# A change to a kernel

A Trainium2 kernel in raw Bass. Each change is traced through the code before it is run; then its result is given, and at the end why.

## The inputs

From the reference program:

~~~python
kernel_name = 'mk_gnn_preln_d4_gnn_r32_41ba97'
~~~

The reference program's inputs, by name, type and shape:

~~~text
x: float32 [3125, 128]
src: int32 [103125]
dst: int32 [103125]
edge_attr_64: float32 [103125, 64]
edge_type_100: int32 [103125]
L0_gnn_msg_w1: float32 [192, 128]
L0_gnn_msg_b1: float32 [128]
L0_gnn_msg_w2: float32 [128, 128]
L0_gnn_msg_b2: float32 [128]
L0_gnn_upd_w1: float32 [256, 128]
L0_gnn_upd_b1: float32 [128]
L0_gnn_upd_w2: float32 [128, 128]
L0_gnn_upd_b2: float32 [128]
L1_gnn_W: float32 [128, 128]
L1_gnn_attn: float32 [256]
L1_gnn_rel_emb: float32 [100, 1]
L2_gnn_W: float32 [128, 128]
L2_gnn_b: float32 [128]
L3_gnn_W_self: float32 [128, 128]
L3_gnn_b_self: float32 [128]
L3_gnn_W_neigh: float32 [128, 128]
L3_gnn_b_neigh: float32 [128]
~~~

## The kernel

This version passes the check below. Parts that the changes do not touch are left out, as marked.

~~~python
from contextlib import ExitStack
import concourse.bass as bass
# ... lines 3 to 8 stand in the diff
AX = mybir.AxisListType
ds = bass.ds
P = 128
D = 128
N = 3125
NT = -(-N // P)
NP = NT * P
NR = N - (NT - 1) * P
ED = 64
E = 103125
EC = -(-E // P)
ER = E - (P - 1) * EC
NREL = 100
BINS = NT * NT
ROW = 68
CH = 13
# ... lines 25 to 38 stand in the diff
    def __call__(self, ins):
        ins.then_inc(self.sem, 1)
        self.count += 1
        self.eng.wait_ge(self.sem, self.count if self.i is None else self.i * self.per + self.count)
# ... lines 43 to 48 left out
        self.count = self.base + total * self.per
        return done
def build(nc, x, src, dst, ea, et, w1, b1, w2, b2, u1, c1, u2, c2,
          W1, attn, rel, W2, bb2, Ws, bs, Wn, bn, out):
    sortd = nc.dram_tensor("sorted_rows", [TT * P, ROW], F32, kind=INTERNAL).ap()
    ar = nc.dram_tensor("count_matrices", [(NT + 1) * P * NT, 2 * P], F32, kind=INTERNAL).ap()
# ... lines 55 to 57 left out
    with ExitStack() as top:
        def tsb(name, shape, dt=F32):
            return top.enter_context(nc.sbuf_tensor(name, shape, dt))
        def sem(name):
            return top.enter_context(nc.semaphore(name))
        X = tsb("X", [P, NT, D])
        H = tsb("H", [P, NT, D])
        HT = tsb("HT", [P, NP])
        ident = tsb("ident", [P, P])
        iota128 = tsb("iota128", [P, P])
        stats = tsb("stats", [P, NT, 6])
        mv = tsb("mv", [P, NT, 2])
        rstd = tsb("rstd", [P, NT])
        nbias = tsb("nbias", [P, NT])
        eps = tsb("eps", [P, 1])
        ones = tsb("ones", [P, P])
        DEG = tsb("DEG", [P, NT])
        wl = {}
        for name in ("w1a", "w2", "u1a", "u1b", "u2", "W1", "W2", "WsT", "WnT"):
            wl[name] = tsb("sb_" + name, [P, P])
        w1b = tsb("sb_w1b", [ED, D])
        brow = {}
# ... lines 80 to 83 left out
        def msb(name, shape, dt=F32):
            return mid.enter_context(nc.sbuf_tensor(name, shape, dt))
        table = msb("table", [P, 4, TCOL])
# ... lines 87 to 136 stand in the diff
                def _(dve):
                    for c, (a, b) in enumerate(CUTS[0::2]):
                        nc.vector.tensor_copy(AGT[:, a:b], num[:, 2 * c, 0:b - a])
                @block.scalar
                def _(act):
                    for c, (a, b) in enumerate(CUTS[1::2]):
                        nc.scalar.activation(AGT[:, a:b], num[:, 2 * c + 1, 0:b - a], ACT.Copy)
        with ExitStack() as ctx:
            wraw = [ctx.enter_context(nc.sbuf_tensor("wraw%d" % k, [P, P], F32)) for k in range(2)]
            tp = ctx.enter_context(nc.psum_tensor("ld_tp", [P, 2, BANK], F32))
            s_ld = sem("loads")
            s_ms = sem("memsets")
            s_x = sem("x_padding")
            s_id = sem("identity")
            s_t = sem("w_transposed")
# ... lines 152 to 166 left out
            def _(pool):
                nc.gpsimd.iota(iota128[:], pattern=[[1, P]], base=0, channel_multiplier=0,
                               allow_small_or_imprecise_dtypes=True)
                nc.gpsimd.memset(ident[:], 0.0).then_inc(s_ms, 1)
                pool.wait_ge(s_ms, 1)
                nc.gpsimd.affine_select(out=ident[:], in_=ident[:], compare_op=ALU.not_equal, fill=1.0, base=0,
                                        pattern=[[-1, P]], channel_multiplier=1).then_inc(s_id, 1)
            @block.vector
            def _(dve):
                nc.vector.memset(X[:], 0.0).then_inc(s_x, 1)
# ... lines 177 to 179 left out
                for k, name in enumerate(("WsT", "WnT")):
                    dve.wait_ge(s_t, k + 1)
                    nc.vector.tensor_copy(wl[name][:], tp[:, k, 0:P])
            @block.tensor
            def _(pe):
                pe.wait_ge(s_id, 1)
# ... lines 186 to 192 stand in the diff
            raw = sb("raw", [P, 3, EC], I32)
            hi = sb("hi", [P, 2, EC], I32)
            lo = sb("lo", [P, 3, EC])
            tile = sb("tile", [P, 2, EC])
# ... lines 197 to 205 left out
            with ExitStack() as ctx:
                SUB = 62
                ohd = ctx.enter_context(nc.sbuf_tensor("ohd", [P, 2, SUB, NT], F16))
                ohs = ctx.enter_context(nc.sbuf_tensor("ohs", [P, 2, SUB, NT], F16))
# ... lines 210 to 212 left out
                cnt = ctx.enter_context(nc.sbuf_tensor("cnt", [NT, 8, NT], F32))
                cnti = ctx.enter_context(nc.sbuf_tensor("cnti", [NT, 2, NT], I32))
# ... lines 215 to 251 left out
                def _(act):
                    act.wait_ge(s_z, 2)
                    z = G * 2
                    sv = sortd.rearrange("(n p k) w -> n p (k w)", p=P, k=z)
                    with act.Fori(0, TT // z) as n:
                        act.dma_start(sv[ds(n, 1)].squeeze(0), zrow[:].rearrange("p k w -> p (k w)")).then_inc(s_zd, 16)
                    act.wait_ge(s_zd, 16 * (TT // z))
# ... lines 259 to 283 left out
                def _(dve):
# ... lines 285 to 296 left out
                    for n in range(EC // SUB):
# ... lines 298 to 304 left out
                        ins.then_inc(s_oh, 1)
                    dve.wait_ge(s_mm, EC // SUB)
                    link(nc.vector.tensor_copy(cnt[:, 0:2, :], hist[:, :, 0:NT]))
                    link(nc.vector.tensor_tensor(cnt[:, 2, :], cnt[:, 0, :], cnt[:, 1, :], ALU.add))
                    link(nc.vector.tensor_scalar(cnt[:, 2, :], cnt[:, 2, :], float(P - 1), float(P), ALU.add, ALU.max))
                    link(nc.vector.tensor_copy(cnti[:, 0, :], cnt[:, 2, :]))
# ... lines 311 to 322 stand in the diff
                        for j in range(TCOL):
                            link(nc.vector.tensor_scalar(junk[:], incb[:], kidx[:, k, j:j + 1], None, ALU.is_le,
                                                         ALU.add, accum_out=table[:, k, j:j + 1]))
                    link(nc.vector.tensor_tensor(table[:, 0, :], table[:, 0, :], table[:, 1, :], ALU.is_equal))
# ... lines 327 to 341 left out
                def _(pe):
                    for n in range(EC // SUB):
                        pe.wait_ge(s_oh, n + 1)
                        for c in range(SUB):
                            a = n * SUB + c
                            last = nc.tensor.matmul(hist[:, a % 2, 0:NT], ohs[:, n % 2, c, :], ohd[:, n % 2, c, :],
# ... lines 348 to 361 left out
                def _(pe):
                    for k in range(4):
                        last = nc.tensor.transpose(tp[:, k, :], table[:, k, :], ident[:])
                    last.then_inc(s_t, 1)
                @block.vector
                def _(dve):
                    dve.wait_ge(s_t, 1)
                    nc.vector.tensor_copy(tT[:], tp[:]).then_inc(s_c, 1)
                    dve.wait_ge(s_b, 80)
                    nc.vector.tensor_copy(tilei[:], tf[:])
# ... lines 372 to 380 left out
            with ExitStack() as ctx:
                rows = ctx.enter_context(nc.sbuf_tensor("rows", [P, 2, CH, ROW], F32))
# ... lines 383 to 406 left out
                    def load(i, h, first):
                        if not first:
                            sp.wait_ge(s_sc[h], i * (16 * CH))
                        c0 = (i * 2 + h) * CH
                        sp.dma_start(rows[0:P - 1, h, :, 0:ED],
                                     ea[0:(P - 1) * EC, :].rearrange("(p c) d -> p c d", c=EC)[:, ds(c0, CH), :]).then_inc(s_row[h], 16)
# ... lines 413 to 514 left out
                def _(pool):
                    def step(i):
                        for h in range(2):
# ... lines 518 to 520 left out
                            for c in range(CH):
                                pool.wait_ge(s_int, i * (2 * CH) + h * CH + c + 1)
                                pool.sem_inc(s_go, 1)
                                pool.indirect_dma_start(
                                    sortd, bass.IndirectOffsetOnAxis(ap=posi[:, h, c:c + 1], axis=0),
                                    rows[:, h, c, :], None).then_inc(s_sc[h], 16)
                    step(0)
                    with pool.Fori(1, NCH // 2) as i:
                        step(i)
                    for h in range(2):
                        pool.wait_ge(s_sc[h], 16 * CH * (NCH // 2))
# ... lines 532 to 711 stand in the diff
            AG = ctx.enter_context(nc.sbuf_tensor("AG", [P, NP], F32))
            Y2 = ctx.enter_context(nc.sbuf_tensor("Y2", [P, 2, BANK], F32))
            c02 = ctx.enter_context(nc.sbuf_tensor("c02", [P, 1], F32))
            tp = ctx.enter_context(nc.psum_tensor("u_tp", [P, 2, BANK], F32))
            tr = ctx.enter_context(nc.psum_tensor("u_tr", [1, 2, BANK], F32))
            mm = ctx.enter_context(nc.psum_tensor("u_mm", [P, 2, BANK], F32))
            po = ctx.enter_context(nc.psum_tensor("u_po", [P, 2, BANK], F32))
            s_t = sem("u_transposed")
            s_tc = sem("u_transposed_copied")
            s_a = sem("u_aggregate")
            s_ac = sem("u_aggregate_copied")
            s_h = sem("u_hidden")
            s_y = sem("u_hidden_02")
            s_hc = sem("u_hidden_done")
            s_o = sem("u_out")
            s_x = sem("u_x")
            s_c = sem("u_bias_02")
# ... lines 729 to 731 left out
            def _(pe):
                def turn(c):
# ... lines 734 to 748 left out
                def hidden(c):
                    a, b = CUTS[c]
                    nc.tensor.matmul(mm[:, 1, 0:b - a], wl["u1a"][:], HT[:, a:b], start=True, stop=False)
                    pe.wait_ge(s_ac, c + 1)
                    nc.tensor.matmul(mm[:, 1, 0:b - a], wl["u1b"][:], AG[:, a:b], start=False, stop=True).then_inc(s_h, 1)
# ... lines 754 to 769 left out
            def _(act):
                nc.scalar.activation(c02[:], c1col[:], ACT.Copy, scale=0.2).then_inc(s_c, 1)
                act.wait_ge(s_c, 1)
                for c, (a, b) in enumerate(CUTS):
# ... lines 774 to 776 left out
                    nc.scalar.activation(Y2[:, c % 2, 0:b - a], mm[:, 1, 0:b - a], ACT.Identity, scale=0.2,
                                         bias=c02[:, 0:1]).then_inc(s_y, 1)
            @block.vector
            def _(dve):
                def copy(c):
                    a, b = CUTS[c]
                    dve.wait_ge(s_t, c + 1)
                    nc.vector.tensor_copy(ST[:, a:b], tp[:, c % 2, 0:b - a])
                    nc.vector.tensor_copy(OD[:, a:b], tr[:, c % 2, 0:b - a]).then_inc(s_tc, 1)
                copy(0)
                for c, (a, b) in enumerate(CUTS):
                    if c + 1 < NC:
                        copy(c + 1)
                    dve.wait_ge(s_y, c + 1)
                    nc.vector.scalar_tensor_tensor(ST[:, a:b], mm[:, 1, 0:b - a], c1col[:, 0:1], Y2[:, c % 2, 0:b - a],
                                                   ALU.add, ALU.max).then_inc(s_hc, 1)
                    for t in range(a // P, b // P):
# ... lines 794 to 800 stand in the diff
            ss = lay.enter_context(nc.sbuf_tensor("ss", [P, 3, NT], F32))
            sd = lay.enter_context(nc.sbuf_tensor("sd", [P, NT], F32))
            mn = lay.enter_context(nc.sbuf_tensor("mn", [P, 2], F32))
            MX = lay.enter_context(nc.sbuf_tensor("MX", [P, NP], F32))
            DG = lay.enter_context(nc.sbuf_tensor("DG", [P, NP], F32))
            with ExitStack() as ctx:
                WT = ctx.enter_context(nc.sbuf_tensor("WT", [P, P], F32))
                at = ctx.enter_context(nc.sbuf_tensor("at", [P, 2], F32))
                wa = ctx.enter_context(nc.sbuf_tensor("wa", [P, 2], F32))
                m1 = ctx.enter_context(nc.sbuf_tensor("m1", [P, 1], F32))
                m2 = ctx.enter_context(nc.sbuf_tensor("m2", [1, 1], F32))
                tp = ctx.enter_context(nc.psum_tensor("s_tp", [P, BANK], F32))
                pw = ctx.enter_context(nc.psum_tensor("s_pw", [P, BANK], F32))
                pss = ctx.enter_context(nc.psum_tensor("s_pss", [P, BANK // 2, 2], F32))
                pt = ctx.enter_context(nc.psum_tensor("s_pt", [1, BANK], F32))
                pb = ctx.enter_context(nc.psum_tensor("s_pb", [P, BANK], F32))
# ... lines 817 to 819 left out
                s_ch = sem("a_chain")
                block = ctx.enter_context(nc.Block())
                @block.sync
                def _(sp):
                    with nc.allow_non_contiguous_dma(reason="the attention vector as two columns"):
                        sp.dma_start(at[:], attn.rearrange("(a d) -> d a", a=2)).then_inc(s_ld, 16)
                    sp.wait_ge(s_ld, 16)
# ... lines 827 to 871 left out
                    def load(s, h):
                        a, b = HALF[h]
                        sp.dma_start(ab[:, a:b, :], arv[ds(s, 1), :, a:b, 0:P].squeeze(0)).then_inc(s_ld[h], 16)
# ... lines 875 to 896 left out
                def _(pool):
                    def step(s, first):
                        for h, (a, b) in enumerate(HALF):
                            pool.wait_ge(s_ld[h], s * 16 + 16)
                            if not first:
                                pool.wait_ge(s_dg, s * 2 + h - 1)
                            nc.gpsimd.tensor_tensor(DGv[:, a:b, :], DGv[:, a:b, :], ab[:, a:b, :], ALU.add).then_inc(s_dg, 1)
                    step(0, True)
                    with pool.Fori(1, NT) as s:
                        step(s, False)
# ... lines 907 to 955 left out
                def _(sp):
                    sp.wait_ge(s_mc, 1)
                    sp.dma_start(nodes_row.rearrange("a (t p) -> (a t) p", p=P), dT[:]).then_inc(s_b, 16)
                    sp.wait_ge(s_b, 16)
                    sp.dma_start(RB[:].rearrange("p a n -> p (a n)"),
                                 nodes_row.rearrange("a n -> (a n)").partition_broadcast(P)).then_inc(s_b, 16)
                    sp.wait_ge(s_b, 32)
# ... lines 963 to 992 left out
                    def load(s, h):
                        a, b = HALF[h]
                        sp.dma_start(arb[:, a:b, :, :].rearrange("p q a d -> p (q a d)"),
                                     arv[ds(s, 1), :, a:b, :].squeeze(0).rearrange("p q c -> p (q c)")).then_inc(s_ld[h], 16)
# ... lines 997 to 1044 left out
                    def step(s, first):
                        for h, (a, b) in enumerate(HALF):
                            pool.wait_ge(s_ax, s * 2 + h + 1)
                            if not first:
                                pool.wait_ge(s_dn, s * 2 + h - 1)
                            nc.gpsimd.tensor_tensor(MXv[:, a:b, :], MXv[:, a:b, :], tmp2[:, a:b, :], ALU.add).then_inc(s_dn, 1)
# ... lines 1051 to 1073 left out
            with ExitStack() as ctx:
# ... lines 1075 to 1078 left out
                s_ch = sem("q_chain")
                s_o = sem("q_out")
                s_x = sem("q_x")
                block = ctx.enter_context(nc.Block())
                @block.tensor
                def _(pe):
                    for t in range(NT):
                        last = nc.tensor.matmul(pden[:, t:t + 1], MX[:, t * P:(t + 1) * P], ones[:, 0:1], start=True, stop=True)
                    last.then_inc(s_d, 1)
                    for t in range(NT):
                        if t >= 2:
                            pe.wait_ge(s_x, t - 1)
                        nc.tensor.matmul(po[:, t % 2, 0:D], DG[:, t * P:(t + 1) * P], wl["W1"][:], start=True, stop=True).then_inc(s_o, 1)
                @block.vector
                def _(dve):
                    link = Chain(dve, s_ch)
                    dve.wait_ge(s_d, 1)
                    link(nc.vector.tensor_scalar(rden[:], pden[:, 0:NT], 1e-30, None, ALU.max))
                    link(nc.vector.reciprocal(rden[:], rden[:]))
                    for t in range(NT):
# ... lines 1099 to 1105 stand in the diff
                ab = ctx.enter_context(nc.sbuf_tensor("ab" + tag, [P, R, NT, P], F32))
                hw = ctx.enter_context(nc.sbuf_tensor("hw" + tag, [P, R, D], F32))
                num = ctx.enter_context(nc.psum_tensor("num" + tag, [P, len(CUTS), BANK], F32))
                s_ld = [sem("g_load%d_" % r + tag) for r in range(R)]
                s_w = sem("g_stationary" + tag)
# ... lines 1111 to 1113 left out
                with nc.Block() as block:
                    @block.sync
                    def _(sp):
                        def load(s, r):
                            sp.dma_start(ab[:, r, :, :], arv[ds(s, 1), :, :, 0:P].squeeze(0)).then_inc(s_ld[r], 16)
# ... lines 1119 to 1154 left out
        with ExitStack() as lay:
# ... lines 1156 to 1164 left out
                def _(dve):
                    link = Chain(dve, s_ch)
                    link(nc.vector.tensor_scalar(dinv[:, 2, :], DEG[:], 1.0, None, ALU.add))
                    link(nc.vector.reciprocal(dinv[:, 1, :], dinv[:, 2, :]))
                    dve.wait_ge(s_a, 1)
                    nc.vector.reciprocal(dinv[:, 0, :], dinv[:, 2, :])
                @block.scalar
                def _(act):
                    act.wait_ge(s_ch, 2)
                    nc.scalar.activation(dinv[:, 2, :], dinv[:, 2, :], ACT.Sqrt).then_inc(s_a, 1)
                @block.sync
                def _(sp):
                    sp.dma_start(bbc[:], bb2.partition_broadcast(P)).then_inc(s_l, 16)
                    sp.wait_ge(s_l, 16)
            gather_product("2", dinv[:, 0, :], AGT)
            with ExitStack() as ctx:
# ... lines 1181 to 1194 left out
                def _(pe):
                    for t in range(NT):
                        if t >= 2:
                            pe.wait_ge(s_z, t - 1)
                        nc.tensor.matmul(pb[:, t % 2, 0:D], HT[:, t * P:(t + 1) * P], wl["W2"][:], start=True, stop=True)
                        nc.tensor.matmul(pa[:, t % 2, 0:D], AGT[:, t * P:(t + 1) * P], wl["W2"][:], start=True,
                                         stop=True).then_inc(s_p, 1)
                @block.scalar
                def _(act):
                    for t in range(NT):
# ... lines 1205 to 1207 left out
                        nc.scalar.activation(Y[:, t % 2, :], pb[:, t % 2, 0:D], ACT.Copy, scale=dinv[:, 1, t:t + 1]).then_inc(s_y, 1)
# ... lines 1209 to 1211 left out
                def _(dve):
                    link = Chain(dve, s_ch)
                    for t in range(NT):
                        dve.wait_ge(s_y, t + 1)
                        nc.vector.scalar_tensor_tensor(Z[:, t, :], pa[:, t % 2, 0:D], dinv[:, 0, t:t + 1], Y[:, t % 2, :],
                                                       ALU.mult, ALU.add).then_inc(s_z, 1)
# ... lines 1218 to 1221 left out
                    link(nc.vector.scalar_tensor_tensor(Q[:], Q[:], 2.0, Q[:], ALU.add, ALU.mult))
                    link(nc.vector.tensor_tensor(Z[:], Z[:], Q[:], ALU.mult))
                    link(nc.vector.tensor_scalar(Q[:], Q[:], 2.0, None, ALU.add))
# ... lines 1225 to 1231 stand in the diff
                Z = ctx.enter_context(nc.sbuf_tensor("Z3", [P, 2, D], F32))
                rdeg = ctx.enter_context(nc.sbuf_tensor("rdeg", [P, NT], F32))
                pa = ctx.enter_context(nc.psum_tensor("pa3", [P, 2, BANK], F32))
                pb = ctx.enter_context(nc.psum_tensor("pb3", [P, 2, BANK], F32))
                s_ch = sem("f_chain")
                s_r = sem("f_degree")
                s_p = sem("f_products")
                s_y = sem("f_neighbours")
                s_z = sem("f_sum")
                s_x = sem("f_x")
# ... lines 1242 to 1253 left out
                def _(act):
                    act.wait_ge(s_r, 1)
                    for t in range(NT):
                        act.wait_ge(s_p, t + 1)
                        if t >= 2:
                            act.wait_ge(s_z, t - 1)
                        nc.scalar.activation(Y[:, t % 2, :], pb[:, t % 2, 0:D], ACT.Copy, scale=rdeg[:, t:t + 1]).then_inc(s_y, 1)
# ... lines 1261 to 1298 left out
~~~

## The check

Each version is built for the chip and then run in the instruction-level simulator with its race detector on. The run must end, and the outputs must be finite and agree with the reference within bounds. A version can fail by a data race, a semaphore race, a deadlock, NaN or inf, wrong values, a read of memory that it has not written, or a refusal by the build. The simulator fills memory that was never written with NaN and refuses most reads of bytes that still belong to an earlier tile.

## Change 1, to the kernel above

~~~diff
--- before.py
+++ after.py
@@ -3,6 +3,7 @@
 from concourse import mybir
 F32 = mybir.dt.float32
 F16 = mybir.dt.float16
+BF16 = mybir.dt.bfloat16
 I32 = mybir.dt.int32
 ALU = mybir.AluOpType
 ACT = mybir.ActivationFunctionType
@@ -25,14 +26,17 @@
 NCH = EC // CH
 assert EC % (2 * CH) == 0
 G = 4
-STEPS = -(-(EC + BINS) // G)
-TT = STEPS * G
+RING = 4
+LOOPS = -(-(EC + BINS + NT * (G - 1)) // (G * RING))
+TT = LOOPS * RING * G
 TCOL = -(-TT // P)
 DUMMY = NT * P * NT
 EPS = 1e-5
 BANK = 512
 CUTS = [(a, min(a + BANK, NP)) for a in range(0, NP, BANK)]
 INTERNAL = "Internal"
+def back(i, k, n):
+    return (i + (k - n) // RING if (k - n) // RING else i), (k - n) % RING
 class Chain:
     def __init__(self, eng, sem):
         self.eng, self.sem, self.count, self.i, self.per = eng, sem, 0, None, 0
@@ -87,50 +91,47 @@
         tilei = msb("tilei", [1, 3, TT], I32)
         keep = msb("keep", [P, TT])
         S = msb("S", [P, NT + 1, D + 1])
-        def layernorm(tag, weights=None):
+        s_ln = {name: sem("ln_" + name) for name in ("stats", "root", "h", "turned", "copied", "chain")}
+        NQ = -(-NT // 4)
+        def layernorm(r):
             with ExitStack() as ctx:
-                tp = ctx.enter_context(nc.psum_tensor("ln_tp" + tag, [P, 2, BANK], F32))
-                s_st = sem("ln_stats" + tag)
-                s_var = sem("ln_var" + tag)
-                s_h = sem("ln_h" + tag)
-                s_t = sem("ln_t" + tag)
-                s_c = sem("ln_c" + tag)
-                s_ch = sem("ln_chain" + tag)
+                tp = ctx.enter_context(nc.psum_tensor("ln_tp%d" % r, [P, 2, BANK], F32))
                 block = ctx.enter_context(nc.Block())
                 @block.vector
                 def _(dve):
-                    link = Chain(dve, s_ch)
+                    link = Chain(dve, s_ln["chain"])
+                    link.count = 2 * r
                     for t in range(NT):
                         last = nc.vector.bn_stats(stats[:, t, :], X[:, t, :])
                     link(last)
                     for t in range(NT):
                         last = nc.vector.bn_aggr(mv[:, t, :], stats[:, t, :])
-                    last.then_inc(s_st, 1)
-                    dve.wait_ge(s_var, 1)
+                    last.then_inc(s_ln["stats"], 1)
+                    dve.wait_ge(s_ln["root"], r + 1)
                     link(nc.vector.reciprocal(rstd[:], rstd[:]))
                     nc.vector.scalar_tensor_tensor(nbias[:], mv[:, :, 0], -1.0, rstd[:],
-                                                   ALU.mult, ALU.mult).then_inc(s_st, 1)
-                    for g in range(0, NT, 4):
-                        k = min(4, NT - g)
-                        dve.wait_ge(s_t, g // 4 + 1)
-                        nc.vector.tensor_copy(HT[:, g * P:(g + k) * P], tp[:, g // 4 % 2, 0:k * P]).then_inc(s_c, 1)
+                                                   ALU.mult, ALU.mult).then_inc(s_ln["stats"], 1)
+                    for g in range(NQ):
+                        k = min(4, NT - 4 * g)
+                        dve.wait_ge(s_ln["turned"], r * NQ + g + 1)
+                        nc.vector.tensor_copy(HT[:, 4 * g * P:(4 * g + k) * P], tp[:, g % 2, 0:k * P]).then_inc(s_ln["copied"], 1)
                 @block.scalar
                 def _(act):
-                    act.wait_ge(s_st, 1)
-                    nc.scalar.activation(rstd[:], mv[:, :, 1], ACT.Sqrt, bias=eps[:, 0:1]).then_inc(s_var, 1)
-                    act.wait_ge(s_st, 2)
+                    act.wait_ge(s_ln["stats"], 2 * r + 1)
+                    nc.scalar.activation(rstd[:], mv[:, :, 1], ACT.Sqrt, bias=eps[:, 0:1]).then_inc(s_ln["root"], 1)
+                    act.wait_ge(s_ln["stats"], 2 * r + 2)
                     for t in range(NT):
                         nc.scalar.activation(H[:, t, :], X[:, t, :], ACT.Relu, bias=nbias[:, t:t + 1],
-                                             scale=rstd[:, t:t + 1]).then_inc(s_h, 1)
+                                             scale=rstd[:, t:t + 1]).then_inc(s_ln["h"], 1)
                 @block.tensor
                 def _(pe):
                     for t in range(NT):
-                        pe.wait_ge(s_h, t + 1)
+                        pe.wait_ge(s_ln["h"], r * NT + t + 1)
                         if t % 4 == 0 and t >= 8:
-                            pe.wait_ge(s_c, t // 4 - 1)
+                            pe.wait_ge(s_ln["copied"], r * NQ + t // 4 - 1)
                         last = nc.tensor.transpose(tp[:, t // 4 % 2, (t % 4) * P:(t % 4 + 1) * P], H[:, t, :], ident[:])
                         if t % 4 == 3 or t == NT - 1:
-                            last.then_inc(s_t, 1)
+                            last.then_inc(s_ln["turned"], 1)
         def evacuate(tag, num, AGT):
             with nc.Block() as block:
                 @block.vector
@@ -186,7 +187,7 @@
                 pe.wait_ge(s_ld, 16 * 19)
                 for k in range(2):
                     nc.tensor.transpose(tp[:, k, 0:P], wraw[k][:], ident[:]).then_inc(s_t, 1)
-        layernorm("0")
+        layernorm(0)
         with ExitStack() as srt:
             def sb(name, shape, dt=F32):
                 return srt.enter_context(nc.sbuf_tensor(name, shape, dt))
@@ -311,12 +312,16 @@
                     link(nc.vector.tensor_single_scalar(cnti[:, 1, :], cnti[:, 0, :], 7, ALU.logical_shift_right))
                     link(nc.vector.tensor_copy(cnt[:, 2, :], cnti[:, 1, :]))
                     link(nc.vector.tensor_tensor_scan(cnt[:, 3, :], ones[0:NT, 0:NT], cnt[:, 2, :], 0.0, ALU.mult, ALU.add))
-                    nc.vector.tensor_copy(cnt[:, 7, 0:1], cnt[:, 3, NT - 1:NT]).then_inc(s_rt, 1)
+                    link(nc.vector.tensor_scalar(cnt[:, 7, 2:3], cnt[:, 3, NT - 1:NT], float(G - 1), None, ALU.add))
+                    link(nc.vector.tensor_copy(cnti[:, 0, 0:1], cnt[:, 7, 2:3]))
+                    link(nc.vector.tensor_single_scalar(cnti[:, 1, 0:1], cnti[:, 0, 0:1], -G, ALU.bitwise_and))
+                    nc.vector.tensor_copy(cnt[:, 7, 0:1], cnti[:, 1, 0:1]).then_inc(s_rt, 1)
                     dve.wait_ge(s_pre, 1)
                     link(nc.vector.tensor_copy(cnt[:, 7, 1:2], pre[:, 0:1]))
                     link(nc.vector.tensor_scalar(cnt[:, 6, :], cnt[:, 3, :], cnt[:, 7, 1:2], None, ALU.add))
                     link(nc.vector.tensor_tensor(cnt[:, 3, :], cnt[:, 6, :], cnt[:, 2, :], ALU.subtract))
                     link(nc.vector.tensor_scalar(cnt[:, 4, :], cnt[:, 3, :], float(P), None, ALU.mult))
+                    link(nc.vector.tensor_tensor(cnt[:, 6, NT - 1:NT], cnt[:, 7, 0:1], cnt[:, 7, 1:2], ALU.add))
                     nc.vector.tensor_tensor(cnt[:, 5, :], cnt[:, 4, :], cnt[:, 0, :], ALU.add).then_inc(s_st, 1)
                     dve.wait_ge(s_bo, 80)
                     for k in range(3):
@@ -532,180 +537,259 @@
         with ExitStack() as ctx:
             def sb(name, shape, dt=F32):
                 return ctx.enter_context(nc.sbuf_tensor(name, shape, dt))
-            NB = 2
-            PN = sb("PN", [P, NT + 1, D])
-            rt = sb("rt", [P, NB, G, ROW])
-            mov = sb("mov", [P, 4, 3 * P + 1])
-            ohs = sb("ohs_e", [P, 4, P])
-            eT = sb("eT", [ED, 4, P])
-            dT = sb("dT", [P, 4, P])
-            y02 = sb("y02", [P, 4, P])
-            acc = sb("acc", [P, 4, 2 * P])
-            pq = ctx.enter_context(nc.psum_tensor("pq", [P, 2, 4, P], F32))
-            px = ctx.enter_context(nc.psum_tensor("px", [P, 2, BANK], F32))
-            pm = ctx.enter_context(nc.psum_tensor("pm", [P, 2, BANK], F32))
+            def pb(name, shape, dt=F32):
+                return ctx.enter_context(nc.psum_tensor(name, shape, dt))
+            PN = sb("PN", [P, NT + 1, 3, D], BF16)
+            pr = sb("pr", [P, 2, 2, D])
+            iota16 = sb("iota16", [P, P], BF16)
+            ident16 = sb("ident16", [P, P], BF16)
+            rt = sb("rt", [P, RING, G, ROW])
+            ohd = sb("ohd_e", [P, RING, G, P], BF16)
+            ohw = sb("ohw_e", [P, RING, G, P])
+            ohs = sb("ohs_e", [P, RING, G, P])
+            ohs16 = sb("ohs16_e", [P, RING, G, P], BF16)
+            dT = sb("dT", [P, 2, G, P], BF16)
+            eT = sb("eT", [ED, 2, G, P])
+            y02 = sb("y02", [P, 2, G, P])
+            hid = sb("hid", [P, 2, G, D + 1])
+            acc = sb("acc", [P, G, 2 * P])
+            pdt = pb("pdt", [P, 2 * G, P], BF16)
+            pet = pb("pet", [P, G, P])
+            px = pb("px", [P, 2, G, P])
+            pm = pb("pm", [P, 2, 2, 2 * P])
+            ps = pb("ps", [P, 2, BANK])
             s_pn = sem("e_pn")
             s_pc = sem("e_pn_copied")
-            s_rt = [sem("e_rows_a"), sem("e_rows_b")]
-            s_oh = sem("e_onehots")
-            s_tp = sem("e_transposed")
-            s_tc = sem("e_transposes_copied")
+            s_pr = sem("e_pn_parts")
+            s_k = sem("e_constants")
+            s_rt = [sem("e_rows%d" % r) for r in range(RING)]
+            s_od = sem("e_dst_onehots")
+            s_os = sem("e_src_onehots")
+            s_o16 = sem("e_src_onehots16")
+            s_td = sem("e_dst_turned")
+            s_te = sem("e_features_turned")
+            s_cd = sem("e_dst_copied")
+            s_ce = sem("e_features_copied")
             s_x = sem("e_hidden")
             s_y = sem("e_hidden_02")
             s_g = sem("e_leaky")
-            s_m = sem("e_products")
+            s_m = sem("e_pair_products")
             s_acc = sem("e_accumulated")
-            s_w = [sem("e_written%d" % k) for k in range(4)]
-            s_one = sem("e_ones")
-            s_sa = sem("e_sums")
+            s_sp = sem("e_group_sums")
+            s_sa = sem("e_sums_added")
+            s_w = [sem("e_written%d" % k) for k in range(G)]
+            s_ro = sem("e_rows_out")
+            s_go = sem("e_pool_passed")
             block = ctx.enter_context(nc.Block())
-            assert STEPS % NB == 0
-            LOOPS = STEPS // NB
-            K = NB * G
             sv = sortd.rearrange("(n j p) w -> n p j w", p=P, j=G)
+            GROUPS = LOOPS * RING
             @block.sync
             def _(sp):
-                def load(n, b):
-                    sp.dma_start(rt[:, b, :, :], sv[ds(n, 1)].squeeze(0)).then_inc(s_rt[b], 16)
-                def step(i, last):
-                    for k in range(K):
-                        n = i * K + k
-                        row = nc.sync.value_load(tilei[0:1, 2, ds(n, 1)], min_val=0, max_val=DUMMY + 3)
-                        sp.wait_ge(s_acc, n + 1)
-                        sp.dma_start(ar[ds(row, P, NT), :], acc[:, k % 4, :]).then_inc(s_w[k % 4], 16)
-                        if k % G == G - 1 and not last:
-                            load(i * NB + NB + k // G, k // G)
-                for b in range(NB):
-                    load(b, b)
+                def load(n, r):
+                    sp.dma_start(rt[:, r, :, :], sv[ds(n, 1)].squeeze(0)).then_inc(s_rt[r], 16)
+                def step(i, k, more):
+                    n = i * RING + k
+                    rows = [nc.sync.value_load(tilei[0:1, 2, ds(n * G + j, 1)], min_val=0, max_val=DUMMY + 3) for j in range(G)]
+                    for j in range(G):
+                        sp.wait_ge(s_acc, n * G + j + 1)
+                        sp.dma_start(ar[ds(rows[j], P, NT), :], acc[:, j, :]).then_inc(s_w[j], 16)
+                    if more:
+                        sp.wait_ge(s_ro, n + 1)
+                        load(n + RING, k)
+                for r in range(RING):
+                    load(r, r)
                 with sp.Fori(0, LOOPS - 1) as i:
-                    step(i, False)
-                step(LOOPS - 1, True)
-                for k in range(4):
-                    sp.wait_ge(s_w[k], 16 * TT // 4)
+                    for k in range(RING):
+                        step(i, k, True)
+                for k in range(RING):
+                    step(LOOPS - 1, k, False)
+                for k in range(G):
+                    sp.wait_ge(s_w[k], 16 * TT // G)
+            @block.gpsimd
+            def _(pool):
+                def step(i, k, first):
+                    n = i * RING + k
+                    pool.wait_ge(s_rt[k], i * 16 + 16)
+                    if not first:
+                        pool.wait_ge(s_m, 2 * (n - RING) + 2)
+                        pool.wait_ge(s_o16, n - RING + 1)
+                    pool.sem_inc(s_go, 1)
+                    for j in range(G):
+                        last = nc.gpsimd.tensor_scalar(ohs[:, k, j, :], iota128[:], rt[:, k, j, ED + 1:ED + 2], None, ALU.is_equal)
+                    last.then_inc(s_os, 1)
+                    pool.wait_ge(s_os, n + 1)
+                    pool.sem_inc(s_ro, 1)
+                for k in range(RING):
+                    step(0, k, True)
+                with pool.Fori(1, LOOPS) as i:
+                    for k in range(RING):
+                        step(i, k, False)
             @block.scalar
             def _(act):
-                def step(i, first):
-                    for k in range(K):
-                        n = i * K + k
-                        act.wait_ge(s_tp, n + 1)
-                        if not (first and k < 4):
-                            act.wait_ge(s_x, n - 3)
-                        nc.scalar.activation(dT[:, k % 4, :], pq[:, k % 2, 0, :], ACT.Copy)
-                        nc.scalar.activation(eT[:, k % 4, :], pq[0:ED, k % 2, 1, :], ACT.Copy).then_inc(s_tc, 1)
-                        if first and k == 0:
-                            continue
-                        half(i, k - 1)
-                def half(i, k):
-                    n = i * K + k
+                def copies(i, k, first):
+                    n = i * RING + k
+                    if not (first and k < 2):
+                        act.wait_ge(s_x, n - 1)
+                    act.wait_ge(s_td, n + 1)
+                    nc.scalar.activation(dT[:, k % 2, :, :], pdt[:, 0:G, :], ACT.Copy).then_inc(s_cd, 1)
+                    act.wait_ge(s_te, n + 1)
+                    nc.scalar.activation(eT[:, k % 2, :, :], pet[0:ED, :, :], ACT.Copy).then_inc(s_ce, 1)
+                    if not first:
+                        act.wait_ge(s_m, 2 * (n - RING) + 2)
+                    act.wait_ge(s_os, n + 1)
+                    nc.scalar.activation(ohs16[:, k, :, :], ohs[:, k, :, :], ACT.Copy).then_inc(s_o16, 1)
+                def scaled(i, k, first):
+                    n = i * RING + k
                     act.wait_ge(s_x, n + 1)
-                    nc.scalar.activation(y02[:, k % 4, :], px[:, k % 2, 0:D], ACT.Copy, scale=0.2).then_inc(s_y, 1)
-                step(0, True)
+                    if not (first and k < 2):
+                        act.wait_ge(s_g, n - 1)
+                    nc.scalar.activation(y02[:, k % 2, :, :], px[:, k % 2, :, :], ACT.Copy, scale=0.2).then_inc(s_y, 1)
+                def step(i, k, first):
+                    copies(i, k, first)
+                    if not (first and k < 1):
+                        scaled(i, k - 1, first)
+                for k in range(RING):
+                    step(0, k, True)
                 with act.Fori(1, LOOPS) as i:
-                    step(i, False)
-                half(LOOPS - 1, K - 1)
+                    for k in range(RING):
+                        step(i, k, False)
+                scaled(LOOPS - 1, RING - 1, False)
             @block.tensor
             def _(pe):
                 for t in range(NT):
                     if t >= 2:
                         pe.wait_ge(s_pc, t - 1)
-                    nc.tensor.matmul(px[:, t % 2, 0:D], HT[:, t * P:(t + 1) * P], wl["w1a"][:], start=True, stop=False)
-                    nc.tensor.matmul(px[:, t % 2, 0:D], ones[0:1, :], brow["b1"][:], start=False, stop=True).then_inc(s_pn, 1)
-                pe.wait_ge(s_pc, NT + 1)
-                def transposes(i, k, first):
-                    n = i * K + k
-                    pe.wait_ge(s_oh, n + 1)
-                    if not (first and k < 2):
-                        pe.wait_ge(s_tc, n - 1)
-                    nc.tensor.transpose(pq[:, k % 2, 0, :], mov[:, k % 4, D + 1:2 * D + 1], ident[:])
-                    nc.tensor.transpose(pq[0:ED, k % 2, 1, :], rt[:, k // G, k % G, 0:ED], ident[:]).then_inc(s_tp, 1)
-                def hidden(i, k, dt, first):
-                    n = i * K + k
-                    pe.wait_ge(s_tc, n + 1)
+                    nc.tensor.matmul(px[:, t % 2, 0, :], HT[:, t * P:(t + 1) * P], wl["w1a"][:], start=True, stop=False)
+                    nc.tensor.matmul(px[:, t % 2, 0, :], ones[0:1, :], brow["b1"][:], start=False, stop=True).then_inc(s_pn, 1)
+                pe.wait_ge(s_k, 1)
+                def turn(i, k, first):
+                    n = i * RING + k
+                    pe.wait_ge(s_od, n + 1)
+                    if not (first and k < 1):
+                        pe.wait_ge(s_ce, n)
+                        pe.wait_ge(s_cd, n)
+                    for j in range(G):
+                        last = nc.tensor.transpose(pdt[:, j, :], ohd[:, k, j, :], ident16[:])
+                    last.then_inc(s_td, 1)
+                    for j in range(G):
+                        last = nc.tensor.transpose(pet[0:ED, j, :], rt[:, k, j, 0:ED], ident[:])
+                    last.then_inc(s_te, 1)
+                def hidden(i, k, first):
+                    n = i * RING + k
+                    dt = [nc.tensor.value_load(tilei[0:1, 0, ds(n * G + j, 1)], min_val=0, max_val=NT) for j in range(G)]
+                    pe.wait_ge(s_cd, n + 1)
+                    pe.wait_ge(s_ce, n + 1)
                     if not (first and k < 2):
                         pe.wait_ge(s_g, n - 1)
-                    nc.tensor.matmul(px[:, k % 2, 0:D], eT[:, k % 4, :], w1b[:], start=True, stop=False)
-                    nc.tensor.matmul(px[:, k % 2, 0:D], dT[:, k % 4, :], PN[:, ds(dt, 1), :].rearrange("p a d -> p (a d)"),
-                                     start=False, stop=True).then_inc(s_x, 1)
+                    for j in range(G):
+                        nc.tensor.matmul(px[:, k % 2, j, :], eT[:, k % 2, j, :], w1b[:],
+                                         start=True, stop=False)
+                        for part in range(3):
+                            last = nc.tensor.matmul(px[:, k % 2, j, :], dT[:, k % 2, j, :],
+                                                    PN[:, ds(dt[j], 1), part, :].squeeze(1), start=False, stop=(part == 2))
+                    last.then_inc(s_x, 1)
                 def products(i, k, first):
-                    n = i * K + k
+                    n = i * RING + k
                     pe.wait_ge(s_g, n + 1)
+                    pe.wait_ge(s_o16, n + 1)
                     if not (first and k < 2):
-                        pe.wait_ge(s_acc, n - 1)
-                    nc.tensor.matmul(pm[:, k % 2, 0:3 * P + 1], ohs[:, k % 4, :], mov[:, k % 4, :], start=True,
-                                     stop=True).then_inc(s_m, 1)
-                def step(i, first):
-                    for k in range(K):
-                        transposes(i, k, first)
-                        if not (first and k < 1):
-                            kk = k - 1
-                            dt = nc.tensor.value_load(tilei[0:1, 0, ds(i * K + kk, 1)], min_val=0, max_val=NT)
-                            hidden(i, kk, dt, first)
-                        if not (first and k < 2):
-                            products(i, k - 2, first)
-                step(0, True)
+                        pe.wait_ge(s_sa, n - 1)
+                    for j in range(G):
+                        q = j // 2
+                        if j % 2 == 0 and not (first and k < 1):
+                            pe.wait_ge(s_acc, (n - 1) * G + 2 * q + 2)
+                        nc.tensor.matmul(pm[:, q, j % 2, 0:P], ohs16[:, k, j, :], ohd[:, k, j, :], start=True, stop=True)
+                        last = nc.tensor.matmul(pm[:, q, j % 2, P:2 * P], ohs[:, k, j, :], ohw[:, k, j, :], start=True, stop=True)
+                        if j % 2:
+                            last.then_inc(s_m, 1)
+                    for j in range(G):
+                        last = nc.tensor.matmul(ps[:, k % 2, 0:D + 1], ohs[:, k, j, :], hid[:, k % 2, j, :],
+                                                start=(j == 0), stop=(j == G - 1))
+                    last.then_inc(s_sp, 1)
+                def step(i, k, first):
+                    turn(i, k, first)
+                    if not (first and k < 1):
+                        hidden(*back(i, k, 1), first)
+                    if not (first and k < 2):
+                        products(*back(i, k, 2), first)
+                for k in range(RING):
+                    step(0, k, True)
                 with pe.Fori(1, LOOPS) as i:
-                    step(i, False)
-                dt = nc.tensor.value_load(tilei[0:1, 0, TT - 1:TT], min_val=0, max_val=NT)
-                hidden(LOOPS - 1, K - 1, dt, False)
-                products(LOOPS - 1, K - 2, False)
-                products(LOOPS - 1, K - 1, False)
+                    for k in range(RING):
+                        step(i, k, False)
+                hidden(LOOPS - 1, RING - 1, False)
+                products(LOOPS - 1, RING - 2, False)
+                products(LOOPS - 1, RING - 1, False)
             @block.vector
             def _(dve):
+                nc.vector.tensor_copy(iota16[:], iota128[:])
+                nc.vector.tensor_copy(ident16[:], ident[:])
+                nc.vector.memset(acc[:], 0.0)
+                nc.vector.memset(hid[:], 1.0)
+                link = Chain(dve, s_pr)
                 for t in range(NT):
                     dve.wait_ge(s_pn, t + 1)
-                    nc.vector.tensor_copy(PN[:, t, :], px[:, t % 2, 0:D]).then_inc(s_pc, 1)
-                nc.vector.memset(PN[:, NT, :], 0.0).then_inc(s_pc, 1)
-                nc.vector.memset(acc[:], 0.0).then_inc(s_one, 1)
-                nc.vector.memset(mov[:], 1.0).then_inc(s_one, 1)
-                dve.wait_ge(s_one, 2)
+                    v = px[:, t % 2, 0, :]
+                    link(nc.vector.tensor_copy(PN[:, t, 0, :], v))
+                    link(nc.vector.tensor_tensor(pr[:, t % 2, 0, :], v, PN[:, t, 0, :], ALU.subtract))
+                    nc.vector.tensor_copy(PN[:, t, 1, :], pr[:, t % 2, 0, :]).then_inc(s_pc, 1)
+                    dve.wait_ge(s_pc, t + 1)
+                    nc.vector.tensor_tensor(PN[:, t, 2, :], pr[:, t % 2, 0, :], PN[:, t, 1, :], ALU.subtract)
+                link(nc.vector.memset(PN[:, NT, :, :], 0.0))
+                dve.drain().then_inc(s_k, 1)
+                dve.wait_ge(s_k, 1)
                 def onehots(i, k, first):
-                    n = i * K + k
-                    if k % G == 0:
-                        dve.wait_ge(s_rt[k // G], i * 16 + 16)
-                    if not (first and k < 4):
-                        dve.wait_ge(s_m, n - 3)
-                    r = rt[:, k // G, k % G, :]
-                    nc.vector.tensor_scalar(ohs[:, k % 4, :], iota128[:], r[:, ED + 1:ED + 2], None, ALU.is_equal)
-                    nc.vector.tensor_scalar(mov[:, k % 4, 2 * D + 1:3 * D + 1], iota128[:], r[:, ED:ED + 1],
-                                            r[:, ED + 2:ED + 3], ALU.is_equal, ALU.mult)
-                    nc.vector.tensor_scalar(mov[:, k % 4, D + 1:2 * D + 1], iota128[:], r[:, ED:ED + 1], None,
-                                            ALU.is_equal).then_inc(s_oh, 1)
+                    n = i * RING + k
+                    dve.wait_ge(s_rt[k], i * 16 + 16)
+                    if not first:
+                        dve.wait_ge(s_m, 2 * (n - RING) + 2)
+                    for j in range(G):
+                        last = nc.vector.tensor_scalar(ohd[:, k, j, :], iota16[:], rt[:, k, j, ED:ED + 1], None, ALU.is_equal)
+                    last.then_inc(s_od, 1)
+                    for j in range(G):
+                        nc.vector.tensor_scalar(ohw[:, k, j, :], iota128[:], rt[:, k, j, ED:ED + 1],
+                                                rt[:, k, j, ED + 2:ED + 3], ALU.is_equal, ALU.mult)
                 def leaky(i, k):
-                    n = i * K + k
+                    n = i * RING + k
                     dve.wait_ge(s_y, n + 1)
-                    nc.vector.tensor_tensor(mov[:, k % 4, 0:D], px[:, k % 2, 0:D], y02[:, k % 4, :], ALU.max).then_inc(s_g, 1)
-                def collect(i, k, st, first):
-                    n = i * K + k
-                    dve.wait_ge(s_m, n + 1)
-                    Sv = S[:, ds(st, 1), :].rearrange("p a d -> p (a d)")
+                    nc.vector.tensor_tensor(hid[:, k % 2, :, 0:D], px[:, k % 2, :, :], y02[:, k % 2, :, :], ALU.max).then_inc(s_g, 1)
+                def collect(i, k, first):
+                    n = i * RING + k
+                    st = nc.vector.value_load(tilei[0:1, 1, ds(n * G, 1)], min_val=0, max_val=NT)
+                    for j in range(G):
+                        if j % 2 == 0:
+                            dve.wait_ge(s_m, 2 * n + j // 2 + 1)
+                        if not (first and k < 1):
+                            dve.wait_ge(s_w[j], n * 16)
+                        if not (first and k < 1 and j < 1):
+                            dve.wait_ge(s_acc, n * G + j)
+                        at = n * G + j
+                        nc.vector.scalar_tensor_tensor(acc[:, j, :], acc[:, (j - 1) % G, :],
+                                                       keep[:, at:at + 1] if isinstance(at, int) else keep[:, ds(at, 1)],
+                                                       pm[:, j // 2, j % 2, :], ALU.mult, ALU.add).then_inc(s_acc, 1)
+                    dve.wait_ge(s_sp, n + 1)
                     if not (first and k < 1):
                         dve.wait_ge(s_sa, n)
-                    nc.vector.tensor_tensor(Sv, Sv, pm[:, k % 2, 0:D + 1], ALU.add).then_inc(s_sa, 1)
-                    if not (first and k < 4):
-                        dve.wait_ge(s_w[k % 4], i * 32 + (k // 4) * 16)
+                    Sv = S[:, ds(st, 1), :].squeeze(1)
+                    nc.vector.tensor_tensor(Sv, Sv, ps[:, k % 2, 0:D + 1], ALU.add).then_inc(s_sa, 1)
+                def step(i, k, first, last):
+                    if not last:
+                        onehots(*back(i, k, -1), first and k + 1 < RING)
                     if not (first and k < 1):
-                        dve.wait_ge(s_acc, n)
-                    nc.vector.scalar_tensor_tensor(acc[:, k % 4, :], acc[:, (k - 1) % 4, :], keep_at(i, k),
-                                                   pm[:, k % 2, D + 1:3 * D + 1], ALU.mult, ALU.add).then_inc(s_acc, 1)
-                def keep_at(i, k):
-                    n = i * K + k
-                    return keep[:, n:n + 1] if isinstance(n, int) else keep[:, ds(n, 1)]
-                def step(i, first):
-                    for k in range(K):
-                        onehots(i, k, first)
-                        if not (first and k < 2):
-                            leaky(i, k - 2)
-                        if not (first and k < 3):
-                            st = nc.vector.value_load(tilei[0:1, 1, ds(i * K + k - 3, 1)], min_val=0, max_val=NT)
-                            collect(i, k - 3, st, first)
-                step(0, True)
-                with dve.Fori(1, LOOPS) as i:
-                    step(i, False)
-                for k in (K - 2, K - 1):
-                    leaky(LOOPS - 1, k)
-                for k in (K - 3, K - 2, K - 1):
-                    st = nc.vector.value_load(tilei[0:1, 1, TT - K + k:TT - K + k + 1], min_val=0, max_val=NT)
-                    collect(LOOPS - 1, k, st, False)
+                        leaky(*back(i, k, 1))
+                    if not (first and k < 2):
+                        collect(*back(i, k, 2), first)
+                onehots(0, 0, True)
+                for k in range(RING):
+                    step(0, k, True, False)
+                with dve.Fori(1, LOOPS - 1) as i:
+                    for k in range(RING):
+                        step(i, k, False, False)
+                for k in range(RING):
+                    step(LOOPS - 1, k, False, k == RING - 1)
+                leaky(LOOPS - 1, RING - 1)
+                collect(LOOPS - 1, RING - 2, False)
+                collect(LOOPS - 1, RING - 1, False)
         with ExitStack() as ctx:
             ST = ctx.enter_context(nc.sbuf_tensor("ST", [P, NP], F32))
             OD = ctx.enter_context(nc.sbuf_tensor("OD", [1, NP], F32))
@@ -794,7 +878,7 @@
                         dve.wait_ge(s_o, t + 1)
                         nc.vector.tensor_tensor(X[:, t, :], X[:, t, :], po[:, t % 2, 0:D], ALU.add).then_inc(s_x, 1)
         mid.close()
-        layernorm("1")
+        layernorm(1)
         arv = ar.rearrange("(s p q) c -> s p q c", p=P, q=NT)
         HALF = [(0, 12), (12, NT)]
         with ExitStack() as lay:
@@ -1099,7 +1183,7 @@
                         dve.wait_ge(s_o, t + 1)
                         nc.vector.scalar_tensor_tensor(X[:, t, :], po[:, t % 2, 0:D], rden[:, t:t + 1], X[:, t, :],
                                                        ALU.mult, ALU.add).then_inc(s_x, 1)
-        layernorm("2")
+        layernorm(2)
         def gather_product(tag, scale, AGT):
             with ExitStack() as ctx:
                 R = 5
@@ -1225,7 +1309,7 @@
                     link(nc.vector.reciprocal(Q[:], Q[:]))
                     link(nc.vector.tensor_tensor(Z[:], Z[:], Q[:], ALU.mult))
                     nc.vector.tensor_tensor(X[:], X[:], Z[:], ALU.add)
-            layernorm("3")
+            layernorm(3)
             gather_product("3", None, AGT)
             with ExitStack() as ctx:
                 Y = ctx.enter_context(nc.sbuf_tensor("Y3", [P, 2, D], F32))
~~~

### Trace

**Step 1, inventory.**
- Header: `BF16`, `RING = 4`, `LOOPS`, a new `TT`, `back`; `STEPS` goes.
- `layernorm(r)`: six shared semaphores in `s_ln`, thresholds offset by `r`, `tp` unchanged.
- Sort: the tile total of each source block is rounded to a multiple of G in `cnt[:,7,0:1]`, and `cnt[:,6,NT-1]` is moved to match.
- Edge block: new SBUF tiles, PSUM `pdt, pet, px, pm, ps`, a ring of four groups, Pool building `ohs`, ACT building `ohs16`, PN in three bf16 parts.
- Call sites: `layernorm(0..3)`.

**Step 2, sizes.** EC = 806, BINS = 625. 806+625+75 = 1506, divided by 16 gives LOOPS = 95 and TT = 1520. TCOL stays 12. Zeroing uses z = 8, and 1520/8 = 190 exactly. The padded tile total is at most 805.7+625+75, below 1520. PSUM: `pdt` 8·128·2 = 2 KiB (1 bank), `pet` 1, `px` 2, `pm` 2, `ps` 2, which is 8 banks exactly. The new SBUF tiles come to about 70 KB beside roughly 80 KB of printed long-lived ones, far from 208 KiB. Semaphores: the edge block goes from 18 to 28, layernorm from 24 to 6, so fewer in total.

**Step 3, layernorm.** NQ = 7. PE increments "turned" at t = 3, 7, ..., 23, 24, seven times. For r = 1 the vector engine waits for 8..14. "stats" rises by 2, "h" by 25 and the chain by 2, matching `link.count = 2 * r`. At t = 8, `r * NQ + 1` frees slot 0. All offsets agree.

**Step 4, sort.** Are groups uniform in source? `(x+3) & -4` makes every block start a multiple of 4, and each new operation is linked. `cnt[:,6,NT-1:NT]` becomes prefix plus padded total, so padding tiles fall in the block's last bin. It reads `cnt[:,7,0:1]`, ordered through `s_pre`. Positions come from `cnt[:,3]`, taken before that overwrite. Whether an unseen engine waits on an absolute chain count is left out of the print.

**Step 5, PN setup.** For t = 2, PE waits `s_pc` ≥ 1, raised after both linked reads of `v`. `pr[:, t%2]` is rewritten two tiles later, after linked operations behind the unlinked subtraction. `dve.drain().then_inc(s_k, 1)` covers PN part 2, the constants, `hid` and `acc`. The subtraction has one PSUM input, which is legal. Three bf16 parts hold about 24 bits.

**Step 6, operands.** The bf16 transpose writes bf16 `pdt`, 128 elements per row from 256-byte offsets: even, aligned runs, the form the Trainium skill's PSUM page calls right. Pool touches only SBUF (`iota128`, `rt`, `ohs`). `px` groups in one bank run one after another, so a later first matmul clears only bits of finished groups. `ps` holds one group per bank. Mixing fp32 and bf16 matmuls in one group still accumulates in fp32.

**Step 7, PSUM handoffs.** `pm` bank q at n = 5, q = 0: PE waits `s_acc` ≥ 4·4+2 = 18, both reads of group 4's pair. `ps[k%2]` at n = 5 waits `s_sa` ≥ 4, group 3 collected. `px` at n = 5 waits `s_g` ≥ 4, leaky(3), itself after the ACT read. `pdt`/`pet` wait `s_cd`, `s_ce` ≥ n. No bank is shared at once.

**Step 8, SBUF reuse except ohs.** `dT`, `eT` at n wait `s_x` ≥ n-1. `y02` waits `s_g` ≥ n-1. `hid[n%2]` is written by leaky(n) in vector step n+1, after collect(n-2) in step n waited `s_sp` ≥ n-1. `ohd`, `ohw`, `ohs16` are read only by pm matmuls at or before the last `s_m` increment of their group (and earlier transposes), so `s_m` ≥ 2(n-4)+2 is enough. `rt`: the load waits for all four `s_acc` and for `s_ro`, covering PE, the vector engine and Pool. `acc[j]` waits `s_w[j]` ≥ 16n.

**Step 9, does anything protect ohs?** Pool rewrites `ohs[:, k]` for group n after `s_m >= 2 * (n - RING) + 2` and `s_o16 >= n - RING + 1`. In `products`, the second `last.then_inc(s_m, 1)` fires at j = 3 of the pm loop. Only after it come `nc.tensor.matmul(ps[:, k % 2, 0:D + 1], ohs[:, k, j, :], hid[...])`, four more reads of `ohs`, signalled by `s_sp`. Pool never waits on `s_sp`.

Take n = 4, slot 0. Pool waits `s_rt[0]` ≥ 32, `s_m` ≥ 2, `s_o16` ≥ 1. The two `s_m` increments of group 0 precede its ps matmuls.

Could the row load carry the order? SP issues load 4 after `s_acc` ≥ 4 and `s_ro` ≥ 1. `s_acc` = 4 is the last accumulation of collect(0), and `dve.wait_ge(s_sp, n + 1)` stands after those accumulations. So `s_acc` shows only `s_m` = 2. `s_ro` is Pool's own progress. `s_o16` ≥ 1 follows copies(0), which saw only turn(0) on PE. No chain reaches the group-0 ps matmuls. Trip n = 5 repeats this: the thresholds are `s_m` ≥ 4 and `s_acc` ≥ 8, and group 1's ps matmuls are again uncovered. A middle trip n = 200 has `s_m` ≥ 394 and the same gap for group 196.

The DMA round trip makes stale values unlikely in practice, but that is timing and not order.

**Step 10, progress.** Vector step n needs products(n-2), which needs leaky(n-2) from step n-1. Load n+4 needs collect(n), done in step n+2, before onehots(n+4) in step n+3. ACT copies(n) needs Pool(n), which needs group n-4. No cycle appears. `s_go` is raised and never waited for, which is harmless. Final waits: `s_w` reaches 16·380 = 6080 = 16·TT/4.

**Step 11, weighing.** The `ohs` write-after-read between Pool and the ps matmuls is unordered on every trip from n = 4, and a race detector that follows order should report it. Doubt remains over whether it credits later `s_m` increments or elapsed time. More runtime-loaded registers are a lesser build risk that the printed lines do not settle. A data race is forecast.

Verdict before the run: it fails with a data race (chance of passing: 27 in 100).

### Result

The version failed with a data race.

~~~text
RaceCondition: Single-core race (core 0)
WRITE(ohs_e) without proper synchronization with prior op READ(ohs_e) which is PE instruction #4181, but this WRITE is only synchronized with PE instructions through #4180.
Prior Instruction I-4096 :  PE Matmult out=[dt.float32@ps_set:[[1024, 128], [1, 129]]] in=[dt.float32@hid_set:[[1032, 128], [1, 129]], dt.float32@ohs_e_set:[[2048, 128], [1, 128]]] start_tensor_calc=True stop_tensor_calc=False tile_size=(128, 128) tile_position=(0, 0) 
Current Instruction I-3542 :  PL TensorScalarPtr out=[dt.float32@ohs_e_set:[[2048, 128], [1, 128]]] in=[dt.float32@iota128_set:[[128, 128], [1, 128]], dt.float32@rt_set+65:[[1088, 128], [1, 1]]] op0=AluOpType.is_equal reverse0=False op1=AluOpType.bypass reverse1=False apply_transpose=False is_tensor_scalar_addr=False is_scalar_tensor_tensor=False is_tensor_tensor_scan=False negate_second_output=False 
~~~

## Trying a fix

Step 9 found this fault. PE instruction #4181, I-4096, is the `ps` matmul of `hid` and `ohs`, with start on and stop off (j = 0). Pool's I-3542 rewrites `ohs_e`, ordered only through #4180, the matmul before it, which fits the second `s_m` increment. Pool needs `s_sp` instead.

~~~diff
--- before.py
+++ after.py
@@ -612,5 +612,5 @@
                     pool.wait_ge(s_rt[k], i * 16 + 16)
                     if not first:
-                        pool.wait_ge(s_m, 2 * (n - RING) + 2)
+                        pool.wait_ge(s_sp, n - RING + 1)
                         pool.wait_ge(s_o16, n - RING + 1)
                     pool.sem_inc(s_go, 1)
~~~

At n = 4 Pool waits for `s_sp` of 1, which the last group-0 reader of `ohs` raises, after both `s_m` increments; so the old order is kept too. No cycle arises: products(n-4) needs only older groups from Pool. `ohs16`, `ohd` and `ohw` end at `s_m`, and `hid` is guarded by collect. No space or semaphore is added. The left-out lines and the untested values may still hide a second fault. Chance of passing: 77 in 100.

The patched version passed the check.

The run confirms that the added order removes the reported race and that no deadlock or second fault shows in the simulator; the patched version was not run on a chip. The patch cures the fault. `s_sp` rises after both `s_m` increments of its group, so dropping the old wait loses no order. It gives up only Pool's freedom to refill a slot during the `ps` matmuls, which was never safe. No other printed place needs mending.

## Why change 1 failed

A slot may be rewritten only after its last reader, so the release must come from the last `ps` matmul of the slot's group or from something ordered after it. The rule comes from the message and the code, and by the Trainium skill's TensorE page matmuls complete in program order. In the earlier passing kernel, one matmul into `pm` was the last reader of `ohs` and carried `s_m` itself.

On a chip the pair is equally unordered, a hazard by the architecture page. But the reload DMA must land first, so whether wrong bytes ever arise is unclear (not run).

The trace in hindsight. Step 9 decided it and holds, with the right buffer, the right pair and the right missing semaphore. One clause of step 4 is too broad: of the new operations, `nc.vector.tensor_copy(cnt[:, 7, 0:1], cnti[:, 1, 0:1])` is not linked but raises `s_rt`, and its reader is ordered through `s_pre`, as the step says further on. Recounted and holding: LOOPS 95, TT 1520, eight banks, 28 and 6 semaphores, `s_m` ≥ 2, 4 and 394 for n = 4, 5 and 200, and 6080 for the final `s_w` waits.

Step 4 left the absolute chain counts to unprinted lines, step 2 took only printed tiles as the long-lived sum, and step 9's remark that stale values are unlikely is a timing estimate. The patched version differs only in Pool's wait, so the register doubt of step 11 and the chain-count doubt of step 4 are settled for build and simulator. The detector did not credit elapsed time or later increments here. The trace named no second fault, and the run of the patched version showed none.

To carry over. When a change adds a further matmul that reads a ring buffer after the matmul carrying the old release semaphore, check that the slot's next writer waits for the new last reader, and follow each indirect path (row reload, accumulate counter) to see whether its increment comes before or after the wait that would carry the order.
